# Loading the first input chunk in two halves, so that its layernorm statistics can start on the first half

A Trainium2 kernel in raw Bass, reviewed for correctness before it was run.

## The reference

~~~python
import numpy as np
import jax
import jax.numpy as jnp
def _softmax(x, axis=-1):
    return jax.nn.softmax(x, axis=axis)
def _gelu(x):
    return jax.nn.gelu(x, approximate=True)
def _silu(x):
    return jax.nn.silu(x)
def _sigmoid(x):
    return jax.nn.sigmoid(x)
def _layernorm(x, axis=-1, eps=1e-05):
    m = jnp.mean(x, axis=axis, keepdims=True)
    v = jnp.var(x, axis=axis, keepdims=True)
    return (x - m) / jnp.sqrt(v + eps)
def _scatter_add(tgt, idx, src, axis=0):
    return tgt.at[idx].add(src)
def _segment_sum(src, seg, n):
    return jax.ops.segment_sum(src, seg, n)
kernel_name = 'mk_prb_d1_jaxref_r4_2d08ed'
def setup_inputs(seed: int=0):
    np.random.seed(seed)
    _w = jnp.asarray
    def _L0_attn_setup():
        import jax, jax.numpy as jnp
        import numpy as np
        D, STATE, CONV = (256, 16, 4)
        B_, L_ = (8, 512)
        def _ssm_forward(x, conv_w, conv_b, Wd, bd, Wb, Wc, log_a, Wg, bg, Wo, bo):
            b, l, d = x.shape
            xt = jnp.transpose(x, (0, 2, 1))
            xc = jax.lax.conv_general_dilated(xt, conv_w, window_strides=(1,), padding=[(CONV - 1, 0)], feature_group_count=d, dimension_numbers=('NCH', 'OIH', 'NCH'))
            xc = jnp.transpose(xc + conv_b[None, :, None], (0, 2, 1))
            xc = jax.nn.silu(xc)
            delta = jax.nn.softplus(jnp.einsum('bld,ed->ble', xc, Wd) + bd)
            Bm = jnp.einsum('bld,nd->bln', xc, Wb)
            Cm = jnp.einsum('bld,nd->bln', xc, Wc)
            A = -jnp.exp(log_a)
            def step(h, inputs):
                dt, bt, ct, xt_ = inputs
                decay = jnp.exp(A[None] * dt[:, :, None])
                inp = dt[:, :, None] * xt_[:, :, None] * bt[:, None, :]
                h = decay * h + inp
                y = jnp.einsum('bdn,bn->bd', h, ct)
                return (h, y)
            h0 = jnp.zeros((b, d, STATE), dtype=x.dtype)
            seq = (jnp.moveaxis(delta, 1, 0), jnp.moveaxis(Bm, 1, 0), jnp.moveaxis(Cm, 1, 0), jnp.moveaxis(xc, 1, 0))
            _, ys = jax.lax.scan(step, h0, seq)
            y = jnp.moveaxis(ys, 0, 1)
            gate = jax.nn.sigmoid(jnp.einsum('bld,ed->ble', x, Wg) + bg)
            return jnp.einsum('bld,ed->ble', y * gate, Wo) + bo
        key = jax.random.key(seed)
        ks = jax.random.split(key, 12)
        s = 0.02
        return {'x': jax.random.normal(ks[0], (B_, L_, D), dtype=jnp.float32), 'conv_w': jax.random.normal(ks[1], (D, 1, CONV), dtype=jnp.float32) * s, 'conv_b': jnp.zeros((D,), dtype=jnp.float32), 'Wd': jax.random.normal(ks[2], (D, D), dtype=jnp.float32) * s, 'bd': jnp.zeros((D,), dtype=jnp.float32), 'Wb': jax.random.normal(ks[3], (STATE, D), dtype=jnp.float32) * s, 'Wc': jax.random.normal(ks[4], (STATE, D), dtype=jnp.float32) * s, 'log_a': jnp.log(jnp.tile(jnp.linspace(1.0, STATE, STATE, dtype=jnp.float32), (D, 1))), 'Wg': jax.random.normal(ks[5], (D, D), dtype=jnp.float32) * s, 'bg': jnp.zeros((D,), dtype=jnp.float32), 'Wo': jax.random.normal(ks[6], (D, D), dtype=jnp.float32) * s, 'bo': jnp.zeros((D,), dtype=jnp.float32)}
    _L0_attn_in = _L0_attn_setup()
    def _L0_ffn_setup():
        import jax, jax.numpy as jnp
        import numpy as np
        INT4_QMAX = 7.0
        def simulate_quantize_int4(w):
            scale = jnp.max(jnp.abs(w)) / INT4_QMAX
            q = jnp.clip(jnp.round(w / scale), -8.0, 7.0)
            return q * scale
        key = jax.random.key(seed)
        k_x, k_w, k_bias, k_a, k_b = jax.random.split(key, 5)
        d_in, features, rank = (256, 256, 16)
        x = jax.random.normal(k_x, (4, 2048, d_in), dtype=jnp.float32)
        kernel = jax.random.normal(k_w, (d_in, features), dtype=jnp.float32)
        bias = jax.random.normal(k_bias, (features,), dtype=jnp.float32)
        a = jax.random.normal(k_a, (d_in, rank), dtype=jnp.float32) * (1.0 / np.sqrt(d_in))
        b = jax.random.normal(k_b, (rank, features), dtype=jnp.float32) * 0.01
        return {'x': x, 'kernel': kernel, 'bias': bias, 'a': a, 'b': b}
    _L0_ffn_in = _L0_ffn_setup()
    _d = {'L0_attn_x': _L0_attn_in['x'], 'L0_attn_conv_w': _L0_attn_in['conv_w'], 'L0_attn_conv_b': _L0_attn_in['conv_b'], 'L0_attn_Wd': _L0_attn_in['Wd'], 'L0_attn_bd': _L0_attn_in['bd'], 'L0_attn_Wb': _L0_attn_in['Wb'], 'L0_attn_Wc': _L0_attn_in['Wc'], 'L0_attn_log_a': _L0_attn_in['log_a'], 'L0_attn_Wg': _L0_attn_in['Wg'], 'L0_attn_bg': _L0_attn_in['bg'], 'L0_attn_Wo': _L0_attn_in['Wo'], 'L0_attn_bo': _L0_attn_in['bo'], 'L0_ffn_kernel': _L0_ffn_in['kernel'], 'L0_ffn_bias': _L0_ffn_in['bias'], 'L0_ffn_a': _L0_ffn_in['a'], 'L0_ffn_b': _L0_ffn_in['b']}
    _x0 = _d['L0_attn_x']
    _d['L0_attn_x'] = jax.random.normal(jax.random.fold_in(jax.random.key(seed), 1), (4, 1024, 256), dtype=_x0.dtype)
    del _x0
    return _d
def reference(L0_attn_x, L0_attn_conv_w, L0_attn_conv_b, L0_attn_Wd, L0_attn_bd, L0_attn_Wb, L0_attn_Wc, L0_attn_log_a, L0_attn_Wg, L0_attn_bg, L0_attn_Wo, L0_attn_bo, L0_ffn_kernel, L0_ffn_bias, L0_ffn_a, L0_ffn_b):
    def _L0_attn_ref(x, conv_w, conv_b, Wd, bd, Wb, Wc, log_a, Wg, bg, Wo, bo):
        import jax, jax.numpy as jnp
        import numpy as np
        D, STATE, CONV = (256, 16, 4)
        B_, L_ = (8, 512)
        def _ssm_forward(x, conv_w, conv_b, Wd, bd, Wb, Wc, log_a, Wg, bg, Wo, bo):
            b, l, d = x.shape
            xt = jnp.transpose(x, (0, 2, 1))
            xc = jax.lax.conv_general_dilated(xt, conv_w, window_strides=(1,), padding=[(CONV - 1, 0)], feature_group_count=d, dimension_numbers=('NCH', 'OIH', 'NCH'))
            xc = jnp.transpose(xc + conv_b[None, :, None], (0, 2, 1))
            xc = jax.nn.silu(xc)
            delta = jax.nn.softplus(jnp.einsum('bld,ed->ble', xc, Wd) + bd)
            Bm = jnp.einsum('bld,nd->bln', xc, Wb)
            Cm = jnp.einsum('bld,nd->bln', xc, Wc)
            A = -jnp.exp(log_a)
            def step(h, inputs):
                dt, bt, ct, xt_ = inputs
                decay = jnp.exp(A[None] * dt[:, :, None])
                inp = dt[:, :, None] * xt_[:, :, None] * bt[:, None, :]
                h = decay * h + inp
                y = jnp.einsum('bdn,bn->bd', h, ct)
                return (h, y)
            h0 = jnp.zeros((b, d, STATE), dtype=x.dtype)
            seq = (jnp.moveaxis(delta, 1, 0), jnp.moveaxis(Bm, 1, 0), jnp.moveaxis(Cm, 1, 0), jnp.moveaxis(xc, 1, 0))
            _, ys = jax.lax.scan(step, h0, seq)
            y = jnp.moveaxis(ys, 0, 1)
            gate = jax.nn.sigmoid(jnp.einsum('bld,ed->ble', x, Wg) + bg)
            return jnp.einsum('bld,ed->ble', y * gate, Wo) + bo
        return _ssm_forward(x, conv_w, conv_b, Wd, bd, Wb, Wc, log_a, Wg, bg, Wo, bo)
    def _L0_ffn_ref(x, kernel, bias, a, b):
        import jax, jax.numpy as jnp
        import numpy as np
        INT4_QMAX = 7.0
        def simulate_quantize_int4(w):
            scale = jnp.max(jnp.abs(w)) / INT4_QMAX
            q = jnp.clip(jnp.round(w / scale), -8.0, 7.0)
            return q * scale
        w = simulate_quantize_int4(kernel)
        y = jnp.einsum('bsd,df->bsf', x, w) + bias
        lora = jnp.einsum('bsr,rf->bsf', jnp.einsum('bsd,dr->bsr', x, a), b)
        return y + lora
    x = L0_attn_x
    xn = _layernorm(x, axis=-1)
    x = x + _L0_attn_ref(xn, L0_attn_conv_w, L0_attn_conv_b, L0_attn_Wd, L0_attn_bd, L0_attn_Wb, L0_attn_Wc, L0_attn_log_a, L0_attn_Wg, L0_attn_bg, L0_attn_Wo, L0_attn_bo) + _L0_ffn_ref(xn, L0_ffn_kernel, L0_ffn_bias, L0_ffn_a, L0_ffn_b)
    return x
_drawn_inputs = setup_inputs
def setup_inputs(seed=0):
    import zlib
    import numpy as np
    out = dict(_drawn_inputs(seed))
    spreads = {'L0_attn_conv_b': (0.0, 0.8),
     'L0_attn_bd': (0.0, 0.8),
     'L0_attn_bg': (0.0, 0.8),
     'L0_attn_bo': (0.0, 0.8)}
    factors = {'L0_attn_conv_w': 8.0,
     'L0_attn_Wd': 8.0,
     'L0_attn_Wb': 8.0,
     'L0_attn_Wc': 8.0,
     'L0_attn_log_a': 8.0,
     'L0_attn_Wg': 8.0,
     'L0_attn_Wo': 8.0,
     'L0_ffn_a': 8.0,
     'L0_ffn_b': 8.0}
    for name, (base, spread) in spreads.items():
        noise = np.random.default_rng([zlib.crc32(name.encode()), seed]).standard_normal(out[name].shape)
        drawn = base * np.exp(spread * noise) if base else spread * noise
        out[name] = jnp.asarray(drawn.astype(out[name].dtype))
    for name, factor in factors.items():
        out[name] = (out[name] * factor).astype(out[name].dtype)
    return out
~~~

## The kernel before

This version passed the check below.

Parts that the change does not touch are left out, as marked.

~~~python
from contextlib import ExitStack
import concourse.bass as bass
from concourse import mybir
ALU = mybir.AluOpType
ACT = mybir.ActivationFunctionType
AX = mybir.AxisListType
F32 = mybir.dt.float32
BF16 = mybir.dt.bfloat16
RMAX = bass.bass_isa.ReduceOp.max
P = 128
Q = 32
ROUND = 12582912.0
SPLIT = 6144.0
QMAX = 7.0
EPS = 1e-5
TILES = 8
FRONT_SLOTS = {0: [("T", 0), ("T", 1)], 1: [("V", 0)], 2: [("V", 1)], 3: [("X", 0)], 5: [("Z", 0), ("Z", 1)]}
AHEAD = {"T": 2, "V": 2, "Z": 2, "X": 1}
SIDE_SLOTS = {0: [("G", -1, 0)], 1: [("C", 0, 1), ("G", -1, 1)], 3: [("C", 0, 2)], 4: [("E", -1, 0)],
              5: [("C", 0, 3)], 7: [("C", 1, 0), ("E", -1, 1)]}
LAST_SIDE_SLOTS = {0: [("G", -1, 0)], 1: [("C", 0, 1), ("G", -1, 1)], 2: [("C", 0, 2)],
                   3: [("C", 0, 3), ("E", -1, 0)], 4: [("E", -1, 1)], 5: [("G", 0, 0)],
                   6: [("G", 0, 1), ("E", 0, 0)]}
OUT_SLOTS = {0: [(-2, 1)], 5: [(-1, 0)]}
LAST_OUT_SLOTS = {0: [(-2, 1)], 4: [(-1, 0)], 5: [(-1, 1)]}
def build_layer(nc, x, conv_w, conv_b, Wd, bd, Wb, Wc, log_a, Wg, bg, Wo, bo, kern, bias, a, b_, out):
    NB, L, D = x.shape
    STATE = Wb.shape[0]
    TAPS = conv_w.shape[2]
    RANK = a.shape[1]
    PAD = TAPS - 1
    HALVES = D // P
    NQ = P // Q
    BLOCKS = HALVES * NQ
    QUADS = STATE // NQ
    CH = 512
    ROW_CHUNKS = L // CH
    NC = NB * ROW_CHUNKS
    TT = CH // P
    SEG = CH + 1
    RING = 5
    XRING = 4
    PARTS = 3
    BCR = 2 * STATE
    OUTS = TT // 2
# ... lines 46 to 48 left out
    def side_slot(c, slot):
        table = SIDE_SLOTS if c < NC - 1 else LAST_SIDE_SLOTS
        return [(kind, c + at, i) for kind, at, i in table.get(slot, []) if 0 <= c + at < NC]
    def out_slot(c, slot):
        table = OUT_SLOTS if c < NC - 1 else LAST_OUT_SLOTS
        return [(c + at, j) for at, j in table.get(slot, []) if c + at >= 0]
    side_uses = [("ab", 0, 0), ("C", 0, 0)]
# ... lines 56 to 67 left out
    with ExitStack() as ctx:
        def sb(name, shape, dt=F32):
            return ctx.enter_context(nc.sbuf_tensor(name, shape, dt))
        def pb(name, shape, dt=F32):
            return ctx.enter_context(nc.psum_tensor(name, shape, dt))
        def sem(name):
            return ctx.enter_context(nc.semaphore(name))
# ... lines 75 to 82 left out
        yg = sb("yg", [P, HALVES, CH])
        xin = sb("xin", [P, 2, TT, D])
        xh = sb("xh", [P, HALVES, CH])
        xc = sb("xc", [P, 2, HALVES, CH])
# ... lines 87 to 105 left out
        cw_col = sb("cw_col", [P, HALVES, TAPS])
        stats = sb("stats", [P, TT, 6])
        mv = sb("mv", [P, TT, 2])
        var_eps = sb("var_eps", [P, TT])
        neg_mean = sb("neg_mean", [P, TT])
        minus_half = sb("minus_half", [P, TT])
        rstd = sb("rstd", [P, TT])
        nmr = sb("nmr", [P, TT])
        mx = sb("mx", [P, 4])
        scale_hi = sb("scale_hi", [P, 1], BF16)
        scale = sb("scale", [P, 8])
        room = u_rep[:, 1].rearrange("p b t -> p (b t)")
        wd_nat = room[:, 0:512].rearrange("p (h d) -> p h d", h=2)
        wg_nat = room[:, 512:1024].rearrange("p (h d) -> p h d", h=2)
        wo_nat = room[:, 1024:1536].rearrange("p (h d) -> p h d", h=2)
        kern_nat = room[:, 1536:2048]
        quant = room[:, 2048:2560]
        q_hi = room[:, 2560:3072]
        q_lo = room[:, 3072:3584]
        q_res = room[:, 3584:4096]
        room2 = dt_rep[:, 1].rearrange("p b t -> p (b t)")
        wbc_nat = room2[0:BCR, 0:D]
        a_nat = room2[:, 256:256 + HALVES * RANK].rearrange("p (h r) -> p h r", h=HALVES)
        b_nat = room2[0:RANK, 512:512 + D]
        aT = room2[0:RANK, 768:768 + D]
        la_nat = room2[:, 1024:1024 + BLOCKS * STATE].rearrange("p (k n) -> p k n", k=BLOCKS)
        pick_f = room2[0:PARTS * BCR, 1152:1152 + BCR]
        brow = room2[:, 1280:1536]
        brow2 = room2[:, 1536:1792]
        b_hi = room2[:, 1792:1920].bitcast(BF16)
        b_mid = room2[:, 1920:2048].bitcast(BF16)
        b_rest = room2[:, 2048:2304]
        b_rest2 = room2[:, 2304:2560]
        spread_q = room2[:, 2560:2560 + NQ * P].rearrange("p (q n d) -> p q n d", q=NQ, n=NQ)
        y_ps = pb("y_ps", [P, HALVES, CH])
        b_ps = pb("b_ps", [P, 2, CH])
        side = pb("side", [P, 2, CH])
        front = pb("front", [P, 2, CH])
        dt0_banks = (b_ps[:, 1], side[:, 0])
        cols_loaded = sem("cols_loaded")
        kern_loaded = sem("kern_loaded")
        wd_loaded = sem("wd_loaded")
        w_loaded = sem("w_loaded")
        ident_made = sem("ident_made")
        pool_memsets = sem("pool_memsets")
        dve_chain = sem("dve_chain")
        absmax_all = sem("absmax_all")
        absmax_own = sem("absmax_own")
        wd_transposed = sem("wd_transposed")
        bca_transposed = sem("bca_transposed")
        w_transposed = sem("w_transposed")
        w_evicted = sem("w_evicted")
        wbc_evicted = sem("wbc_evicted")
        aT_evicted = sem("aT_evicted")
        a_exp = sem("a_exp")
        a_ready = sem("a_ready")
        cols_halved = sem("cols_halved")
        taps_made = sem("taps_made")
        picks_made = sem("picks_made")
        bias_made = sem("bias_made")
        u0_filled = sem("u0_filled")
        dt0_filled = sem("dt0_filled")
        dt0_used = sem("dt0_used")
        u0_copied = [sem(f"u0_copied{i}") for i in range(2)]
        x_loaded = [sem(f"x_loaded{i}") for i in range(2)]
        ln_stats = sem("ln_stats")
        ln_link = sem("ln_link")
        rstd_ready = sem("rstd_ready")
        nmr_ready = sem("nmr_ready")
        xn_ready = sem("xn_ready")
        pad_ready = sem("pad_ready")
        front_filled = [sem(f"front_filled{i}") for i in range(2)]
        front_drained = [sem(f"front_drained{i}") for i in range(2)]
        xc_ready = sem("xc_ready")
        sp_abs = sem("sp_abs")
        sp_exp = sem("sp_exp")
        sp_ready = sem("sp_ready")
        dt_ready = sem("dt_ready")
        u_ready = sem("u_ready")
        bc_hi = sem("bc_hi")
        bc_mid = sem("bc_mid")
        bc_ready = sem("bc_ready")
        dt_spread = sem("dt_spread")
        u_spread = sem("u_spread")
        b_filled = sem("b_filled")
        side_filled = [sem(f"side_filled{i}") for i in range(2)]
        side_drained = [sem(f"side_drained{i}") for i in range(2)]
        decay_ready = sem("decay_ready")
        inp_ready = sem("inp_ready")
        scanned = sem("scanned")
        h_ready = sem("h_ready")
        prod_ready = sem("prod_ready")
        last_prod_ready = sem("last_prod_ready")
        summed = sem("summed")
        y_gated = sem("y_gated")
        xres_loaded = [sem(f"xres_loaded{i}") for i in range(OUTS)]
        out_stored = [sem(f"out_stored{i}") for i in range(OUTS)]
        SPREAD = 16 * NQ * NQ
        COLS = 4
        W_DMAS = 12
        x_chunk = x.rearrange("b (c t p) d -> (b c) p t d", p=P, c=ROW_CHUNKS)
        x_pair = x.rearrange("b (j t p) d -> (b j) p t d", p=P, t=2)
        out_pair = out.rearrange("b (j t p) d -> (b j) p t d", p=P, t=2)
        def wait_filled(eng, sems, use):
            bank, n = use
            eng.wait_ge(sems[bank], n + 1)
        def wait_free(eng, sems, use):
            bank, n = use
            if n > 0:
                eng.wait_ge(sems[bank], n)
        block = ctx.enter_context(nc.Block())
        @block.sync
        def _(sp):
            def load_x(c):
                if c >= 2:
                    wait_filled(sp, front_filled, front_use("T", c - 2, 1))
                sp.dma_start(xin[:, c % 2], x_chunk[c]).then_inc(x_loaded[c % 2], 16)
            def to_states(made, rep, c, done):
                for q in range(NQ):
                    for n4 in range(NQ):
                        dst = rep[Q * n4:Q * n4 + Q, c % 2, q:q + NQ + 1:NQ]
                        sp.dma_start(dst, made[Q * q:Q * q + Q]).then_inc(done, 16)
            def spread_dt(c):
                sp.wait_ge(dt_ready, HALVES * (c + 1))
                if c > 1:
                    sp.wait_ge(decay_ready, TILES * (c - 1))
                to_states(sp_lin, dt_rep, c, dt_spread)
            def spread_u(c):
                sp.wait_ge(u_ready, HALVES * (c + 1))
                if c > 1:
                    sp.wait_ge(inp_ready, TILES * (c - 1))
                to_states(sp_log, u_rep, c, u_spread)
            def load_res(c, j):
                if c > 0:
                    sp.wait_ge(out_stored[j], 16 * c)
                sp.dma_start(xres[:, j], x_pair[OUTS * c + j]).then_inc(xres_loaded[j], 16)
            def store(c, j):
                bank, n = side_use("E", c, j)
                sp.wait_ge(side_drained[bank], n + 1)
                sp.dma_start(out_pair[OUTS * c + j], xres[:, j]).then_inc(out_stored[j], 16)
            load_x(0)
            sp.dma_start(cw_col[:], conv_w.rearrange("(h p) o k -> p h (o k)", p=P)).then_inc(cols_loaded, 16)
            for col, vec in ((cb_col, conv_b), (bd_col, bd), (bg_col, bg)):
                sp.dma_start(col[:], vec.rearrange("(h p) -> p h", p=P),
                             allow_slow_non_contiguous=True).then_inc(cols_loaded, 16)
            sp.dma_start(kern_nat.rearrange("p (h f) -> p h f", h=HALVES),
                         kern.rearrange("(h p) f -> p h f", p=P)).then_inc(kern_loaded, 16)
            load_x(1)
            sp.dma_start(wd_nat, Wd.rearrange("(h p) d -> p h d", p=P)).then_inc(wd_loaded, 16)
            sp.dma_start(wbc_nat[0:STATE, :], Wb).then_inc(w_loaded, 16)
            sp.dma_start(wbc_nat[STATE:BCR, :], Wc).then_inc(w_loaded, 16)
            sp.dma_start(a_nat, a.rearrange("(h p) r -> p h r", p=P)).then_inc(w_loaded, 16)
            sp.dma_start(b_nat, b_).then_inc(w_loaded, 16)
            for nat, w in ((wg_nat, Wg), (wo_nat, Wo)):
                sp.dma_start(nat, w.rearrange("(h p) d -> p h d", p=P)).then_inc(w_loaded, 16)
            for n4 in range(NQ):
                sp.dma_start(la_nat[Q * n4:Q * n4 + Q],
                             log_a.rearrange("(k p) n -> p k n", p=Q)).then_inc(w_loaded, 16)
            for row, vec in ((brow, bo), (brow2, bias)):
                sp.dma_start(row, vec.rearrange("(o d) -> o d", o=1).broadcast_to([P, D])).then_inc(w_loaded, 16)
            load_x(2)
            load_x(3)
            spread_dt(0)
            for c in range(NC):
                if c > 0:
                    load_res(c - 1, 0)
                if c + 1 < NC:
                    spread_dt(c + 1)
                if c > 1:
                    store(c - 2, 1)
                if c > 0:
                    load_res(c - 1, 1)
                if c + 1 < NC:
                    spread_u(c + 1)
                if c + 4 < NC:
                    load_x(c + 4)
                if c > 0:
                    store(c - 1, 0)
            load_res(NC - 1, 0)
            store(NC - 2, 1)
            load_res(NC - 1, 1)
            for j in range(OUTS):
                store(NC - 1, j)
            for s in out_stored:
                sp.wait_ge(s, 16 * NC)
        @block.gpsimd
        def _(pool):
            nc.gpsimd.memset(ident[:], 0.0).then_inc(pool_memsets, 1)
            pool.wait_ge(pool_memsets, 1)
            nc.gpsimd.affine_select(out=ident[:], in_=ident[:], compare_op=ALU.not_equal, fill=1.0, base=0,
                                    pattern=[[-1, P]], channel_multiplier=1).then_inc(ident_made, 1)
            nc.gpsimd.memset(decay[:, :, :, 0:1], 0.0).then_inc(pool_memsets, 1)
            nc.gpsimd.memset(minus_half[:], -0.5).then_inc(pool_memsets, 1)
            pool.wait_ge(pool_memsets, 3)
            def inv_std(c):
                pool.wait_ge(ln_stats, c + 1)
                if c > 0:
                    pool.wait_ge(xn_ready, c)
                nc.gpsimd.tensor_tensor(rstd[:], var_eps[:], minus_half[:], ALU.pow).then_inc(rstd_ready, 1)
                pool.wait_ge(rstd_ready, c + 1)
                nc.gpsimd.tensor_tensor(nmr[:], neg_mean[:], rstd[:], ALU.mult).then_inc(nmr_ready, 1)
            def delta_of(c):
                for h in range(HALVES):
                    pool.wait_ge(sp_ready, HALVES * c + h + 1)
                    nc.gpsimd.tensor_tensor(sp_lin[:, h], sp_lin[:, h], sp_log[:, h],
                                            ALU.add).then_inc(dt_ready, 1)
            def u_of(c):
                for h in range(HALVES):
                    pool.wait_ge(dt_ready, HALVES * c + h + 1)
                    nc.gpsimd.tensor_tensor(sp_log[:, h], sp_lin[:, h], xc[:, c % 2, h],
                                            ALU.mult).then_inc(u_ready, 1)
            def times_c(c, i):
                t = TILES * c + i
                m, h = divmod(i, HALVES)
                if h == 0:
                    bank, n = side_use("C", c, m)
                    pool.wait_ge(side_drained[bank], n + 1)
                if c % ROW_CHUNKS < ROW_CHUNKS - 1:
                    pool.wait_ge(h_ready, TILES * (c // ROW_CHUNKS) + i + 1)
                else:
                    pool.wait_ge(scanned, t + 1)
                steps = hbuf[:, t % RING, :, 1:SEG]
                nc.gpsimd.tensor_tensor(steps, steps, c_sb[:, m].unsqueeze(1).broadcast_to([P, NQ, CH]),
                                        ALU.mult).then_inc(prod_ready, 1)
            inv_std(0)
            pool.wait_ge(absmax_own, 1)
            nc.gpsimd.partition_all_reduce(mx[:, 3:4], mx[:, 2:3], P, RMAX).then_inc(absmax_all, 1)
            inv_std(1)
            inv_std(2)
            for c in range(NC):
                for i in range(TILES):
                    if i == 2 and c + 3 < NC:
# ... lines 338 to 351 left out
        def _(act):
            def norm(c):
                act.wait_ge(nmr_ready, c + 1)
                for tt in range(TT):
                    ins = nc.scalar.activation(xin[:, c % 2, tt], xin[:, c % 2, tt], ACT.Identity,
                                               bias=nmr[:, tt:tt + 1], scale=rstd[:, tt:tt + 1])
                ins.then_inc(xn_ready, 1)
            def evict_T(c, h):
# ... lines 360 to 365 left out
            def pad(c):
                ahead = xnT[:, c % XRING, :, 0:PAD]
                if c % ROW_CHUNKS == 0:
                    nc.scalar.memzero(ahead).then_inc(pad_ready, 1)
                else:
                    nc.scalar.copy(ahead, xnT[:, (c - 1) % XRING, :, CH:CH + PAD]).then_inc(pad_ready, 1)
            def conv_act(c, h):
# ... lines 373 to 407 left out
            def make_decay(c, i):
                t = TILES * c + i
                m, h = divmod(i, HALVES)
                if i == (0 if c > 0 else 1):
                    act.wait_ge(dt_spread, SPREAD * (c + 1))
                if t >= 2:
                    act.wait_ge(scanned, t - 1)
                for q in range(NQ):
                    k = NQ * h + q
                    ins = nc.scalar.activation(decay[:, i % 2, q, 1:SEG], dt_rep[:, c % 2, k], ACT.Exp,
                                               scale=a_col[:, k, m:m + 1])
                ins.then_inc(decay_ready, 1)
            def copy_c(c, m):
                use = side_use("C", c, m)
                if c > 0:
                    act.wait_ge(prod_ready, TILES * (c - 1) + HALVES * (m + 1))
                wait_filled(act, side_filled, use)
                nc.scalar.copy(c_sb[:, m], side[:, use[0]]).then_inc(side_drained[use[0]], 1)
            def gate(c, h):
                use = side_use("G", c, h)
                wait_filled(act, side_filled, use)
                nc.scalar.activation(yg[:, h], side[:, use[0]], ACT.Tanh, scale=0.5,
                                     bias=bg_col[:, h:h + 1]).then_inc(side_drained[use[0]], 1)
            def drain_out(c, j):
                use = side_use("E", c, j)
                wait_filled(act, side_filled, use)
                nc.scalar.copy(xres[:, j].rearrange("p t d -> p (t d)"), side[:, use[0]]).then_inc(
                    side_drained[use[0]], 1)
            pad(0)
            norm(0)
            for h in range(HALVES):
                evict_T(0, h)
            norm(1)
            act.wait_ge(wd_transposed, 1)
            nc.scalar.copy(WdT[:].rearrange("p h d -> p (h d)"), y_ps[:, 0]).then_inc(w_evicted, 1)
            act.wait_ge(cols_halved, 1)
            act.wait_ge(w_loaded, 16 * W_DMAS)
            for n4 in range(NQ):
                src = la_nat[Q * n4:Q * n4 + Q].rearrange("p k (m n) -> p k m n", n=NQ)[:, :, :, n4]
                ins = nc.scalar.activation(a_col[Q * n4:Q * n4 + Q], src, ACT.Exp)
            ins.then_inc(a_exp, 1)
            for h in range(HALVES):
                conv_act(0, h)
            for h in range(HALVES):
                evict_T(1, h)
            pad(1)
            act.wait_ge(w_transposed, 1)
            nc.scalar.copy(WgT[:].rearrange("p h d -> p (h d)"), y_ps[:, 1]).then_inc(w_evicted, 1)
            nc.scalar.mul(WoT[:].rearrange("p h d -> p (h d)"), b_ps[:, 0], 0.5).then_inc(w_evicted, 1)
            for h in range(HALVES):
                softplus_exp(0, h)
            softplus_log(0)
            bc_high(0)
            def copy_u0(k):
                act.wait_ge(u0_filled, k + 1)
                nc.scalar.copy(u_rep[:, 0, k], y_ps[:, 0]).then_inc(u0_copied[0], 1)
            copy_u0(0)
            copy_u0(2)
            act.wait_ge(a_ready, 1)
            act.wait_ge(pool_memsets, 2)
            for q in range(NQ):
                act.wait_ge(dt0_filled, q + 1)
                nc.scalar.activation(decay[:, 0, q, 1:SEG], dt0_banks[q % 2], ACT.Exp, scale=a_col[:, q, 0:1]
                                     ).then_inc(dt0_used if q < NQ - 1 else decay_ready, 1)
            copy_u0(4)
            copy_u0(6)
            copy_c(0, 0)
            conv_act(1, 0)
            norm(2)
            for c in range(NC):
                for i in range(TILES):
                    if i + 1 < TILES:
                        make_decay(c, i + 1)
                    for chunk, j in out_slot(c, i):
                        drain_out(chunk, j)
                    if i == 1 and c == 0:
                        for h in range(HALVES):
                            softplus_exp(1, h)
                    if i in (2, 3) and c + 2 < NC:
                        conv_act(c + 2, i - 2)
                    for kind, chunk, m in side_slot(c, i):
                        if kind == "G":
                            gate(chunk, m)
                        if kind == "C":
                            copy_c(chunk, m)
                    if i == 0 and c == 0:
                        conv_act(1, 1)
                    if i == 2 and c == 0:
                        softplus_log(1)
                    if i == 0 and c == 1:
                        softplus_log(2)
                    if i == 0 and c + 2 < NC:
                        for h in range(HALVES):
                            evict_T(c + 2, h)
                        pad(c + 2)
                    if i == 3 and c + 1 < NC:
                        bc_high(c + 1)
                    if i == 4 and c + 3 < NC:
                        norm(c + 3)
                    if i in (5, 6) and 0 < c < NC - 2:
                        softplus_exp(c + 2, i - 5)
                    if i == 7 and 0 < c < NC - 2:
                        softplus_log(c + 2)
                    if i + 1 == TILES and c + 1 < NC:
                        make_decay(c + 1, 0)
                    if i == 7 and c == 0:
                        for h in range(HALVES):
                            softplus_exp(2, h)
            for j in range(OUTS):
                drain_out(NC - 1, j)
        @block.vector
        def _(dve):
            chain = [0]
            def link(ins):
                chain[0] += 1
                ins.then_inc(dve_chain, 1)
                dve.wait_ge(dve_chain, chain[0])
            def norm_stats(c):
                dve.wait_ge(x_loaded[c % 2], 16 * (c // 2 + 1))
                if c > 0:
                    dve.wait_ge(nmr_ready, c)
                for tt in range(TT):
                    ins = nc.vector.bn_stats(stats[:, tt], xin[:, c % 2, tt])
                ins.then_inc(ln_link, 1)
                dve.wait_ge(ln_link, 2 * c + 1)
                for tt in range(TT):
                    ins = nc.vector.bn_aggr(mv[:, tt], stats[:, tt])
                ins.then_inc(ln_link, 1)
                dve.wait_ge(ln_link, 2 * c + 2)
                nc.vector.tensor_scalar(var_eps[:], mv[:, :, 1], EPS, None, ALU.add)
                nc.vector.tensor_scalar(neg_mean[:], mv[:, :, 0], -1.0, None, ALU.mult).then_inc(ln_stats, 1)
            def silu(c, h):
                bank, n = front_use("V", c, h)
                dve.wait_ge(front_drained[bank], n + 1)
                nc.vector.scalar_tensor_tensor(out=xc[:, c % 2, h], in0=xc[:, c % 2, h], scalar=1.0,
                                               in1=xh[:, h], op0=ALU.add, op1=ALU.mult).then_inc(xc_ready, 1)
            def bc_split(c):
                bank, n = front_use("X", c, 0)
                dve.wait_ge(bc_hi, c + 1)
                nc.vector.tensor_tensor(bc_rest[:], front[0:2 * BCR, bank], bc_parts[0:2 * BCR, c % 2],
                                        ALU.subtract).then_inc(front_drained[bank], 1)
                dve.wait_ge(front_drained[bank], n + 1)
                nc.vector.tensor_copy(bc_parts[0:2 * BCR, c % 2], bc_rest[:]).then_inc(bc_mid, 1)
                dve.wait_ge(bc_mid, c + 1)
                nc.vector.tensor_tensor(bc_parts[0:BCR, c % 2], bc_rest[0:BCR], bc_parts[0:BCR, c % 2],
                                        ALU.subtract).then_inc(bc_ready, 1)
            def times_b(c, i):
                t = TILES * c + i
                m, h = divmod(i, HALVES)
                if i == 0 and c > 0:
                    dve.wait_ge(u_spread, SPREAD * c)
                if i < HALVES and c == 0:
                    for copied in u0_copied:
                        dve.wait_ge(copied, NQ // 2 * (i + 1))
                if h == 0:
                    dve.wait_ge(b_filled, QUADS * c + m + 1)
                if t >= RING:
                    dve.wait_ge(summed, t - RING + 1)
                tile = hbuf[:, t % RING]
                if c % ROW_CHUNKS == 0:
                    nc.vector.memset(tile[:, :, 0:1], 0.0)
                else:
                    nc.vector.tensor_copy(tile[:, :, 0], h_state[:, m, h])
                nc.vector.tensor_tensor(tile[:, :, 1:SEG], u_rep[:, c % 2, NQ * h:NQ * h + NQ],
                                        b_ps[:, m % 2].unsqueeze(1).broadcast_to([P, NQ, CH]),
                                        ALU.mult).then_inc(inp_ready, 1)
            def scan(c, i):
                t = TILES * c + i
                dve.wait_ge(inp_ready, t + 1)
                dve.wait_ge(decay_ready, t + 1)
                tile = hbuf[:, t % RING].rearrange("p s l -> p (s l)")
                nc.vector.tensor_tensor_scan(tile, decay[:, i % 2].rearrange("p s l -> p (s l)"), tile, 0.0,
                                             ALU.mult, ALU.add).then_inc(scanned, 1)
            def keep_state(c, i):
                t = TILES * c + i
                m, h = divmod(i, HALVES)
                dve.wait_ge(scanned, TILES * c + i + 1)
                nc.vector.tensor_copy(h_state[:, m, h], hbuf[:, t % RING, :, CH]).then_inc(h_ready, 1)
            def last_product():
                i = TILES - 1
                t = TILES * (NC - 1) + i
                bank, n = side_use("C", NC - 1, QUADS - 1)
                dve.wait_ge(side_drained[bank], n + 1)
                dve.wait_ge(scanned, t + 1)
                steps = hbuf[:, t % RING, :, 1:SEG]
                nc.vector.tensor_tensor(steps, steps, c_sb[:, QUADS - 1].unsqueeze(1).broadcast_to([P, NQ, CH]),
                                        ALU.mult).then_inc(last_prod_ready, 1)
            def gate_y(c, h):
                bank, n = side_use("G", c, h)
                dve.wait_ge(side_drained[bank], n + 1)
                dve.wait_ge(summed, TILES * (c + 1) - HALVES + h + 1)
                nc.vector.scalar_tensor_tensor(out=yg[:, h], in0=yg[:, h], scalar=1.0, in1=y_ps[:, h],
                                               op0=ALU.add, op1=ALU.mult).then_inc(y_gated, 1)
            nc.vector.memset(ones[:], 1.0)
            nc.vector.memset(bias_parts[:], 0.0)
            norm_stats(0)
            dve.wait_ge(cols_loaded, 16 * COLS)
            nc.vector.tensor_scalar(cb_col[:], cb_col[:], 0.5, None, ALU.mult)
            nc.vector.tensor_scalar(bg_col[:], bg_col[:], 0.5, None, ALU.mult).then_inc(cols_halved, 1)
            link(nc.vector.tensor_scalar(cw_col[:], cw_col[:], 0.5, None, ALU.mult))
            dve.wait_ge(ident_made, 1)
            for n in range(HALVES * TAPS):
                h, k = divmod(n, TAPS)
                ins = nc.vector.tensor_scalar(taps[:, n], ident[:], cw_col[:, h, k:k + 1], None, ALU.mult)
            ins.then_inc(taps_made, 1)
            norm_stats(1)
            dve.wait_ge(kern_loaded, 16)
            nc.vector.tensor_reduce(mx[:, 0:1], kern_nat, AX.X, ALU.max)
            link(nc.vector.tensor_reduce(mx[:, 1:2], kern_nat, AX.X, ALU.min))
            nc.vector.scalar_tensor_tensor(out=mx[:, 2:3], in0=mx[:, 1:2], scalar=-1.0, in1=mx[:, 0:1],
                                           op0=ALU.mult, op1=ALU.max).then_inc(absmax_own, 1)
            link(nc.vector.tensor_tensor(pick_f, ident[0:96, 0:32], ident[0:96, 32:64], ALU.add))
            link(nc.vector.tensor_tensor(pick_f, pick_f, ident[0:96, 64:96], ALU.add))
            nc.vector.tensor_copy(pick[:], pick_f.unsqueeze(2).broadcast_to([PARTS * BCR, BCR, Q]))
            nc.vector.tensor_copy(spread_q, ident[:].rearrange("p (q d) -> p q d", q=NQ).unsqueeze(2)
                                  .broadcast_to([P, NQ, NQ, Q]))
            link(nc.vector.tensor_tensor(sum_n4[:], ident[:, 0:Q], ident[:, Q:2 * Q], ALU.add))
            link(nc.vector.tensor_tensor(sum_n4[:], sum_n4[:], ident[:, 2 * Q:3 * Q], ALU.add))
            nc.vector.tensor_tensor(sum_n4[:], sum_n4[:], ident[:, 3 * Q:4 * Q], ALU.add).then_inc(picks_made, 1)
            dve.wait_ge(absmax_all, 1)
            s0, s_neg, s_lo, s_res, s_q, s_inv, ns_hi, ns_lo = (scale[:, i:i + 1] for i in range(8))
            link(nc.vector.tensor_scalar(s0, mx[:, 3:4], 1.0 / QMAX, None, ALU.mult))
            link(nc.vector.tensor_copy(scale_hi[:], s0))
            link(nc.vector.tensor_tensor(s_lo, s0, scale_hi[:], ALU.subtract))
            link(nc.vector.scalar_tensor_tensor(out=s_res, in0=scale_hi[:], scalar=-QMAX, in1=mx[:, 3:4],
                                                op0=ALU.mult, op1=ALU.add))
            link(nc.vector.scalar_tensor_tensor(out=s_res, in0=s_lo, scalar=-QMAX, in1=s_res,
                                                op0=ALU.mult, op1=ALU.add))
            link(nc.vector.scalar_tensor_tensor(out=s_q, in0=s_res, scalar=1.0 / QMAX, in1=s0,
                                                op0=ALU.mult, op1=ALU.add))
            link(nc.vector.reciprocal(s_inv, s_q))
            link(nc.vector.tensor_copy(scale_hi[:], s_q))
            link(nc.vector.tensor_tensor(ns_lo, scale_hi[:], s_q, ALU.subtract))
            link(nc.vector.tensor_scalar(ns_hi, scale_hi[:], -1.0, None, ALU.mult))
            link(nc.vector.tensor_scalar(s_neg, s_q, -1.0, None, ALU.mult))
            link(nc.vector.tensor_scalar(quant, kern_nat, s_inv, None, ALU.mult))
            link(nc.vector.tensor_scalar(q_hi, quant, SPLIT, None, ALU.add))
            link(nc.vector.tensor_scalar(q_hi, q_hi, -SPLIT, None, ALU.add))
# ... lines 646 to 725 left out
        def _(pe):
            def transposes(c):
                pe.wait_ge(xn_ready, c + 1)
                for h in range(HALVES):
                    use = front_use("T", c, h)
                    wait_free(pe, front_drained, use)
                    for tt in range(TT):
                        ins = nc.tensor.transpose(front[:, use[0], tt * P:(tt + 1) * P],
                                                  xin[:, c % 2, tt, h * P:(h + 1) * P], ident[:])
                    ins.then_inc(front_filled[use[0]], 1)
            def conv(c, h):
# ... lines 737 to 776 left out
            def sum_states(c, i):
# ... lines 778 to 783 left out
                if t + 1 < TILES * NC:
                    pe.wait_ge(prod_ready, t + 1)
                else:
                    pe.wait_ge(last_prod_ready, 1)
                for q in range(NQ):
# ... lines 789 to 799 left out
            def out_product_x(c, j):
                use = side_use("E", c, j)
                wait_free(pe, side_drained, use)
                nc.tensor.matmul(side[:, use[0]], ones[:], bias_parts[:].rearrange("p t d -> p (t d)"),
                                 start=True, stop=False)
                for tt in range(2):
                    tok = (2 * j + tt) * P
                    for h in range(HALVES):
                        nc.tensor.matmul(side[:, use[0], tt * D:(tt + 1) * D],
                                         xnT[:, c % XRING, h, PAD + tok:PAD + tok + P], Wff[:, h],
                                         start=False, stop=False)
# ... lines 811 to 813 left out
            def out_product_y(c, j):
                use = side_use("E", c, j)
                pe.wait_ge(y_gated, HALVES * (c + 1))
                for tt in range(2):
                    tok = (2 * j + tt) * P
                    for h in range(HALVES):
                        ins = nc.tensor.matmul(side[:, use[0], tt * D:(tt + 1) * D], yg[:, h, tok:tok + P],
                                               WoT[:, h], start=False, stop=(tt == 1 and h == HALVES - 1))
                ins.then_inc(side_filled[use[0]], 1)
            def transpose_w(dst, nat):
# ... lines 824 to 913 left out
_INS = ['L0_attn_x', 'L0_attn_conv_w', 'L0_attn_conv_b', 'L0_attn_Wd', 'L0_attn_bd', 'L0_attn_Wb', 'L0_attn_Wc',
        'L0_attn_log_a', 'L0_attn_Wg', 'L0_attn_bg', 'L0_attn_Wo', 'L0_attn_bo', 'L0_ffn_kernel', 'L0_ffn_bias',
        'L0_ffn_a', 'L0_ffn_b']
def kernel(**inputs):
# ... lines 918 to 923 left out
    for name in _INS:
        v = _np.ascontiguousarray(inputs[name])
        arrays[f"in_{name}_dram"] = v
        args.append(nc.dram_tensor(f"in_{name}_dram", v.shape, _mybir.dt.from_np(v.dtype), kind="ExternalInput").ap())
    shape = inputs['L0_attn_x'].shape
    args.append(nc.dram_tensor("out_0_dram", shape, _mybir.dt.float32, kind="ExternalOutput").ap())
# ... lines 930 to 933 left out
~~~

## The change

The first chunk of `x` heads the start-up chain: nothing downstream can run until its layernorm statistics exist. The change splits that 512 KiB load into two DMAs of two token tiles each. The Vector engine then runs `bn_stats` on tiles 0 and 1 while tiles 2 and 3 are still arriving. Later chunks keep their single load, and the wait thresholds on the even-slot semaphore grow by 16 to cover the extra DMA.

~~~diff
--- before.py
+++ after.py
@@ -218,9 +218,10 @@
         def _(sp):
             def load_x(c):
                 if c >= 2:
                     wait_filled(sp, front_filled, front_use("T", c - 2, 1))
-                sp.dma_start(xin[:, c % 2], x_chunk[c]).then_inc(x_loaded[c % 2], 16)
+                for half in (slice(0, TT // 2), slice(TT // 2, TT)) if c == 0 else (slice(0, TT),):
+                    sp.dma_start(xin[:, c % 2, half], x_chunk[c][:, half]).then_inc(x_loaded[c % 2], 16)
             def to_states(made, rep, c, done):
                 for q in range(NQ):
                     for n4 in range(NQ):
                         dst = rep[Q * n4:Q * n4 + Q, c % 2, q:q + NQ + 1:NQ]
@@ -522,12 +523,14 @@
                 chain[0] += 1
                 ins.then_inc(dve_chain, 1)
                 dve.wait_ge(dve_chain, chain[0])
             def norm_stats(c):
-                dve.wait_ge(x_loaded[c % 2], 16 * (c // 2 + 1))
+                dve.wait_ge(x_loaded[c % 2], 16 * (c // 2 + 1) + (16 if c > 0 and c % 2 == 0 else 0))
                 if c > 0:
                     dve.wait_ge(nmr_ready, c)
                 for tt in range(TT):
+                    if c == 0 and tt == TT // 2:
+                        dve.wait_ge(x_loaded[0], 32)
                     ins = nc.vector.bn_stats(stats[:, tt], xin[:, c % 2, tt])
                 ins.then_inc(ln_link, 1)
                 dve.wait_ge(ln_link, 2 * c + 1)
                 for tt in range(TT):
~~~

## The check

The check is the build for the chip, then a run in the instruction-level simulator with its race detector on. The run must end, and the outputs must be finite and agree with the reference within bounds. The ways it can end:

A. it passes
B. a data race: two accesses to the same memory (SBUF, PSUM or DRAM) that nothing orders, a PSUM bank conflict among them
C. a semaphore race: a wait that different increments can meet, or an increment or clear that is not ordered with a wait and can change what the wait sees
D. deadlock or hang: instructions wait on each other for ever, whether the build finds the cycle, the simulator stops, or the run times out
E. NaN or inf turns up in an output or on the way
F. wrong values: finite, but they differ from the reference by more than the check allows
G. a read of memory that was never written or still holds another tile's data, or an access out of bounds
H. the build refuses the kernel: no space, an operand or instruction that the hardware rules do not allow, or a check of the builder such as low-precision accumulation
I. the chip stops the program with an error

## The review, before the run

**First wait on the split load (least trusted).** `load_x(0)` now issues two DMAs back to back from the SP queue. They write `xin[:, 0, 0:2]` and `xin[:, 0, 2:4]`, and each ends in `.then_inc(x_loaded[c % 2], 16)` on the same semaphore, `x_loaded[0]`. SP does not wait between them, so both are in flight together.

The Vector engine's first wait is `x_loaded[0] >= 16*(0 // 2 + 1) + 0 = 16`. It then runs `bn_stats` on tiles 0 and 1. The final value is 32, so 16 is an intermediate value with two increments outstanding. The second half's 16 can meet it as well as the first half's.

On hardware a mixture of both can meet it too. The Trainium skill's page "DMA: Bandwidth & Descriptors" says a DMA's 16 is made of single increments from separate engines. It also says completion is not FIFO per issuing engine, and that two in-flight DMAs sharing a semaphore can satisfy a wait before the earlier one has landed. With 128 partitions each half runs on 16 engines. For example, 10 engines done with half 0 and 6 of those also done with half 1 gives 16, with half 0 still missing six engines' partitions. Issue order on SP does not close this.

The second wait, `dve.wait_ge(x_loaded[0], 32)`, is sound because 32 needs both DMAs complete. It comes after tiles 0 and 1 are read, so it cannot protect them.

**How the rest of the kernel treats this.**
- `cols_loaded` and `w_loaded` are waited on only at their full totals, 64 and 16·`W_DMAS`.
- `xres_loaded` and `out_stored` have one semaphore per slot.
- `u0_copied` is split in two, and the Vector engine waits on each.
- `spread_dt(1)` adds to `dt_spread` only after `dt_ready` reaches 4. That needs `softplus_log(1)`, which ACT issues after its wait for `SPREAD`.
- Before the change `x_loaded[0]` had one load in flight: `load_x(2)` waits on `front_filled` for chunk 0, downstream of `norm_stats(0)`.

The changed wait is the only visible one on a partial DMA count with another increment in flight.

**Later counts.** Slot 0 reaches 32 after chunk 0, 48 after chunk 2 and 64 after chunk 4. The waits are 32+16=48 and 48+16=64. Slot 1 has no split: chunk 1 waits 16 and chunk 3 waits 32. All match, so there is no hang.

**Reuse of `xin`.** `load_x(2)` follows chunk 0's transposes through `xn_ready`, `nmr_ready` and `ln_stats`, hence after the wait for 32. Its increment cannot meet a chunk 0 wait. Safe.

**Shapes and bounds.** `TT` is 4, so the slices are 0:2 and 2:4. Both sides are [128, 2, 256] fp32. The conditional expression in the `for` yields two slices for c = 0 and one full slice otherwise. Safe.

**Data and NaN.** If the simulator completes the first DMA before the second, tiles 0 and 1 hold the right data and the values are correct. A stale read would appear as unwritten memory or a data race on `xin`. The ambiguous semaphore wait is the more direct fault and should be reported at the wait itself.

**Numerics, PSUM, other engines.** Nothing changes: the same `bn_stats` instructions run in the same order, and no PSUM bank is touched. ACT's `norm(0)` waits on `nmr_ready`, after all four tiles are counted.

**Repair.** Give the second half its own semaphore. Chunk 0 then waits for 16 on each, and the extra 16 in the later thresholds goes away.

Chances: A 0.10, B 0.07, C 0.79, D 0.01, E 0.005, F 0.005, G 0.01, H 0.01, I 0.00.

Forecast: C.

## The result

The version failed with a semaphore race.

~~~text
SemaphoreRace: DVE (I-1501) waits for semaphore $126 x_loaded0 >= 16, which can be met by SP (I-52) (incremented it to 16) and also by SP (I-53) (incremented it to 32): on hardware the wait may pass after either.
~~~

## The repair

A later version passed the same check. Against the failing version:

~~~diff
--- before.py
+++ after.py
@@ -161,18 +161,19 @@
         a_ready = sem("a_ready")
         cols_halved = sem("cols_halved")
         taps_made = sem("taps_made")
         picks_made = sem("picks_made")
         bias_made = sem("bias_made")
         u0_filled = sem("u0_filled")
         dt0_filled = sem("dt0_filled")
         dt0_used = sem("dt0_used")
         u0_copied = [sem(f"u0_copied{i}") for i in range(2)]
+        x0_loaded = [sem(f"x0_loaded{i}") for i in range(2)]
         x_loaded = [sem(f"x_loaded{i}") for i in range(2)]
         ln_stats = sem("ln_stats")
         ln_link = sem("ln_link")
         rstd_ready = sem("rstd_ready")
         nmr_ready = sem("nmr_ready")
         xn_ready = sem("xn_ready")
         pad_ready = sem("pad_ready")
         front_filled = [sem(f"front_filled{i}") for i in range(2)]
         front_drained = [sem(f"front_drained{i}") for i in range(2)]
@@ -213,20 +214,24 @@
             bank, n = use
             if n > 0:
                 eng.wait_ge(sems[bank], n)
         block = ctx.enter_context(nc.Block())
         @block.sync
         def _(sp):
             def load_x(c):
                 if c >= 2:
                     wait_filled(sp, front_filled, front_use("T", c - 2, 1))
-                for half in (slice(0, TT // 2), slice(TT // 2, TT)) if c == 0 else (slice(0, TT),):
-                    sp.dma_start(xin[:, c % 2, half], x_chunk[c][:, half]).then_inc(x_loaded[c % 2], 16)
+                if c > 0:
+                    sp.dma_start(xin[:, c % 2], x_chunk[c]).then_inc(x_loaded[c % 2], 16)
+                else:
+                    for part, loaded in enumerate(x0_loaded):
+                        tiles = slice(part * TT // 2, (part + 1) * TT // 2)
+                        sp.dma_start(xin[:, 0, tiles], x_chunk[0][:, tiles]).then_inc(loaded, 16)
             def to_states(made, rep, c, done):
                 for q in range(NQ):
                     for n4 in range(NQ):
                         dst = rep[Q * n4:Q * n4 + Q, c % 2, q:q + NQ + 1:NQ]
                         sp.dma_start(dst, made[Q * q:Q * q + Q]).then_inc(done, 16)
             def spread_dt(c):
                 sp.wait_ge(dt_ready, HALVES * (c + 1))
                 if c > 1:
                     sp.wait_ge(decay_ready, TILES * (c - 1))
@@ -499,43 +504,45 @@
                         softplus_log(2)
                     if i == 0 and c + 2 < NC:
                         for h in range(HALVES):
                             evict_T(c + 2, h)
                         pad(c + 2)
                     if i == 3 and c + 1 < NC:
                         bc_high(c + 1)
                     if i == 4 and c + 3 < NC:
                         norm(c + 3)
-                    if i in (5, 6) and 0 < c < NC - 2:
-                        softplus_exp(c + 2, i - 5)
+                    late = 1 if c == 1 else 0
+                    if i in (5 + late, 6 + late) and 0 < c < NC - 2:
+                        softplus_exp(c + 2, i - 5 - late)
                     if i == 7 and 0 < c < NC - 2:
                         softplus_log(c + 2)
                     if i + 1 == TILES and c + 1 < NC:
                         make_decay(c + 1, 0)
                     if i == 7 and c == 0:
                         for h in range(HALVES):
                             softplus_exp(2, h)
             for j in range(OUTS):
                 drain_out(NC - 1, j)
         @block.vector
         def _(dve):
             chain = [0]
             def link(ins):
                 chain[0] += 1
                 ins.then_inc(dve_chain, 1)
                 dve.wait_ge(dve_chain, chain[0])
             def norm_stats(c):
-                dve.wait_ge(x_loaded[c % 2], 16 * (c // 2 + 1) + (16 if c > 0 and c % 2 == 0 else 0))
+                if c > 0:
+                    dve.wait_ge(x_loaded[c % 2], 16 * ((c + 1) // 2))
                 if c > 0:
                     dve.wait_ge(nmr_ready, c)
                 for tt in range(TT):
-                    if c == 0 and tt == TT // 2:
-                        dve.wait_ge(x_loaded[0], 32)
+                    if c == 0 and tt % 2 == 0:
+                        dve.wait_ge(x0_loaded[tt // 2], 16)
                     ins = nc.vector.bn_stats(stats[:, tt], xin[:, c % 2, tt])
                 ins.then_inc(ln_link, 1)
                 dve.wait_ge(ln_link, 2 * c + 1)
                 for tt in range(TT):
                     ins = nc.vector.bn_aggr(mv[:, tt], stats[:, tt])
                 ins.then_inc(ln_link, 1)
                 dve.wait_ge(ln_link, 2 * c + 2)
                 nc.vector.tensor_scalar(var_eps[:], mv[:, :, 1], EPS, None, ALU.add)
                 nc.vector.tensor_scalar(neg_mean[:], mv[:, :, 0], -1.0, None, ALU.mult).then_inc(ln_stats, 1)
~~~

## Which parts matter

Each of these was run through the same check:

- the repair without its part at lines 508 to 509 (from `if i in (5, 6) and 0 < c < NC - 2:`) of the failing version: passed the check
- only the part of the repair at lines 527 to 527 (from `dve.wait_ge(x_loaded[c % 2], 16 * (c // 2 + 1) + (16 if c > 0 and c % `) of the failing version: read memory that it had not written, or went out of bounds ("RuntimeError: Attempt to read data for sbuf tensor xin (id: 15) accessed memory that's uninitialized")
- the repair without its part at lines 222 to 223 (from `for half in (slice(0, TT // 2), slice(TT // 2, TT)) if c == 0 else (sl`) of the failing version: deadlocked ("DeadlockException: Deadlock detected! / simulate(): machine quiescent with 59 timeline(s) still parked — deadlock: /   core 0 I-1501: parked on SemWait { wait: SyncWait { sync_type: semaphore, id: 126, ant_name: Some("x0_loaded0"), wait_mode: sem_ge_imm, wait_value: Some(16), wait_reg: None }, receive_overhead_ns: 7 }")
- the repair without its part at lines 527 to 527 (from `dve.wait_ge(x_loaded[c % 2], 16 * (c // 2 + 1) + (16 if c > 0 and c % `) of the failing version: deadlocked ("DeadlockException: Deadlock detected! / simulate(): machine quiescent with 47 timeline(s) still parked — deadlock: /   core 0 I-1501: parked on SemWait { wait: SyncWait { sync_type: semaphore, id: 128, ant_name: Some("x_loaded0"), wait_mode: sem_ge_imm, wait_value: Some(16), wait_reg: None }, receive_overhead_ns: 11 }")
- the repair without its part at lines 531 to 532 (from `if c == 0 and tt == TT // 2:`) of the failing version: read memory that it had not written, or went out of bounds ("RuntimeError: Attempt to read data for sbuf tensor xin (id: 15) accessed memory that's uninitialized")
- only the part of the repair at lines 170 to 170 (from `x_loaded = [sem(f"x_loaded{i}") for i in range(2)]`) of the failing version: failed with a semaphore race, as before

## Why

**The fault.** Chunk 0's load became two DMAs that count on one semaphore:

`sp.dma_start(xin[:, c % 2, half], x_chunk[c][:, half]).then_inc(x_loaded[c % 2], 16)`

For c = 0 the `for half in ...` loop runs twice. SP issues `xin[:, 0, 0:2]` and then `xin[:, 0, 2:4]` with no wait between them, and both add 16 to `x_loaded[0]`.

The first wait of `norm_stats(0)` is `16 * (c // 2 + 1) + (16 if c > 0 and c % 2 == 0 else 0)`, which is 16 for c = 0. Chunk 0's two halves bring the semaphore to 32, so 16 is half of what is in flight. It does not say whose half it is. The wait is meant to say that tiles 0 and 1 have landed, and the second DMA's increment can meet it as well.

The tool reports this: the Vector engine's wait on `x_loaded0 >= 16` can be met by I-52 (to 16) and by I-53 (to 32). Both are SP instructions, and they are the two halves. Issue order on one queue does not order their completion.

The second wait, `dve.wait_ge(x_loaded[0], 32)`, needs both DMAs and is sound. It stands after the `bn_stats` of tiles 0 and 1, so it cannot protect them.

**The repair.** Three parts work together, along with the declaration of `x0_loaded`.
- The load gives each half its own semaphore: `.then_inc(loaded, 16)` over `x0_loaded`.
- Chunk 0 waits `dve.wait_ge(x0_loaded[tt // 2], 16)` before tiles 0 and 2. Each 16 is now the full count of one DMA, so only that DMA can meet the wait.
- The other chunks wait `16 * ((c + 1) // 2)`. Chunk 0 no longer counts on `x_loaded[0]`, so chunks 2 and 4 need 16 and 32 there. Chunks 1 and 3 need 16 and 32 on slot 1, as before.

This is a cure: the ambiguity is gone and the overlap is kept.

**What the partial runs show.**
- The declaration alone left the race as it was.
- Without the new load, nothing increments `x0_loaded`, and the run deadlocked on `x0_loaded0`.
- Without the new chunk wait, the Vector engine parks at the head of `norm_stats(0)` on `x_loaded0` at 16. The first increment there now comes from `load_x(2)`, later in SP's code. That load waits for chunk 0's transposes, which wait for `xn_ready`, `nmr_ready` and `ln_stats`, and `norm_stats(0)` itself raises `ln_stats` at its end. The cycle is closed.
- With the new chunk wait but not the two `x0_loaded` waits, nothing guards tile 0, and `xin` was read uninitialised. Applying the new chunk wait alone to the failing version gave the same error.

The `late` change to `softplus_exp` has nothing to do with the fault: the repair passed without it.

**Not settled.** No run shows whether the failing version's output values would have been right in the simulator's order. Waiting for 32 before tile 0 should also remove the race, at the cost of the overlap (not run).

## On a chip

Yes, it can do harm on a chip: the Trainium skill's page "DMA: Bandwidth & Descriptors" says that a DMA's 16 is the sum of increments from engines that finish independently, and reports stale partitions on trn2 when two DMAs in flight shared one semaphore. Here `bn_stats` could read partitions of tiles 0 or 1 that had not landed, which would give wrong mean and variance for those tokens with no error. No chip run of this kernel is shown.

## The review in hindsight

The review named the cause and the letter. The deciding step was to set the wait's value against the full count of chunk 0's two DMAs: "The final value is 32, so 16 is an intermediate value with two increments outstanding." It then refused issue order as a defence and noted that the wait for 32 comes after the reads it would have to protect.

It separated this wait from `load_x(2)`'s increment, which is ordered after chunk 0's statistics. The tool's message likewise names only the two halves.

It also ranked the outcomes well, putting the ambiguous wait ahead of a data race or a stale read. Its proposed repair keeps the first half on `x_loaded[0]` and moves only the second. That differs from the repair shown and was not run, but its counts are consistent with the code. No real flaw stands out.

## What to carry to other kernels

When one DMA is split into several, check every wait that counts on its semaphore: a value below the total in flight does not name which part has landed, even when one queue issues all the parts. Give each part that is waited for separately its own semaphore, or wait for the full total. Then recount every threshold on the old semaphore, the first included, and check that each part still has a wait: the repair's load run with the old first wait deadlocked, and the new chunk wait without the waits for the halves read unwritten memory.
